# A change to a kernel

A Trainium2 kernel in raw Bass. Each change is traced through the code before it is run; then its result is given, and at the end why.

## The inputs

The reference program's inputs, by name, type and shape:

~~~text
x: float32 [64, 128, 128]
ctx_1024: float32 [64, 77, 128]
mask_BxS2_ik1: int32 [64, 77]
L0_attn_Wq: float32 [128, 128]
L0_attn_Wk: float32 [128, 128]
L0_attn_Wv: float32 [128, 128]
L0_attn_Wo: float32 [128, 128]
L0_xattn_Wq: float32 [128, 128]
L0_xattn_bq: float32 [128]
L0_xattn_Wk: float32 [128, 128]
L0_xattn_bk: float32 [128]
L0_xattn_Wv: float32 [128, 128]
L0_xattn_bv: float32 [128]
L0_xattn_Wo: float32 [128, 128]
L0_xattn_bo: float32 [128]
L0_ffn_W_r: float32 [128, 128]
L0_ffn_W_k: float32 [128, 128]
L0_ffn_W_v: float32 [128, 128]
L0_ffn_mu_r: float32 [128]
L0_ffn_mu_k: float32 [128]
~~~

## The kernel

This version passes the check below. Parts that the changes do not touch are left out, as marked.

~~~python
from contextlib import ExitStack
import concourse.bass as bass
from concourse import mybir
F32 = mybir.dt.float32
BF16 = mybir.dt.bfloat16
I32 = mybir.dt.int32
ALU = mybir.AluOpType
ACT = mybir.ActivationFunctionType
AX_X = mybir.AxisListType.X
P = 128
BATCH, T, D = 64, 128, 128
TC = 77
H, DH = 16, 8
G = H // 2
QB = 4
NQ = BATCH // QB
NT, NC = QB * T, QB * TC
WIN = 64
HALF = T // 2
SCALE = float(DH) ** -0.5
EPS = 1e-5
MASKED = -1e30
MASK_WEIGHT = -100.0
QPART = (0, 1, 2, 0, 1, 0)
KPART = (0, 0, 0, 1, 1, 2)
NSTACK = 2 * len(QPART) * DH
SHIFT_SELF = NSTACK
BIAS_CROSS = NSTACK
SHIFT_CROSS = NSTACK + 3
ST_SLOT = (0, 1, 0, 1, 0, 0, 0, 0)
def decoder_layer(nc, x, ctx, mask, wq, wk, wv, wo, cwq, cbq, cwk, cbk, cwv, cbv, cwo, cbo,
# ... lines 32 to 35 left out
    def scratch(name, shape):
        return nc.dram_tensor(name, shape, BF16).ap()
# ... lines 38 to 43 left out
    with ExitStack() as stack:
        def sb(name, shape, dt=F32):
            return stack.enter_context(nc.sbuf_tensor(name, shape, dt))
        def sem(name):
            return stack.enter_context(nc.semaphore(name))
# ... lines 49 to 72 left out
        x_in = sb("x_in", [P, QB, D])
# ... lines 74 to 84 left out
        q_stack = sb("q_stack", [P, 2, G, QB, T], BF16)
# ... lines 86 to 89 left out
        max_hi = sb("max_hi", [G * QB, 2, T], BF16)
        max_mid = sb("max_mid", [G * QB, 2, T], BF16)
# ... lines 92 to 103 left out
        cq_stack = sb("cq_stack", [P, 2, G, QB, T], BF16)
# ... lines 105 to 108 left out
        cmax_hi = sb("cmax_hi", [2 * G * QB, T], BF16)
        cmax_mid = sb("cmax_mid", [2 * G * QB, T], BF16)
# ... lines 111 to 121 left out
        score = [stack.enter_context(nc.psum_tensor(f"score{n}", [P, 1024], F32)) for n in range(2)]
        sums = [stack.enter_context(nc.psum_tensor(f"sums{n}", [P, 4, T], F32)) for n in range(2)]
        proj = [stack.enter_context(nc.psum_tensor(f"proj{n}", [P, 512], F32)) for n in range(2)]
# ... lines 125 to 147 left out
        xnT_made = sem("xnT_made")
# ... lines 149 to 169 left out
        max_hi_ready = sem("max_hi_ready")
        max_mid_ready = sem("max_mid_ready")
        shift_in = sem("shift_in")
# ... lines 173 to 197 left out
        cv_ready = sem("cv_ready")
# ... lines 199 to 206 left out
        cmax_hi_ready = sem("cmax_hi_ready")
        cmax_mid_ready = sem("cmax_mid_ready")
        cshift_in = sem("cshift_in")
        csT_made = sem("csT_made")
        cexp_done = sem("cexp_done")
        cpv_done = sem("cpv_done")
        cden_ready = sem("cden_ready")
# ... lines 214 to 229 left out
        def schedule(eng, step):
            step(-1, False, False, False, True)
            step(0, False, False, True, True)
            step(1, False, True, True, True)
            step(2, True, True, True, True)
            with eng.Fori(3, NQ - 1) as s:
                step(s, True, True, True, True)
            step(NQ - 1, True, True, True, False)
            step(NQ, True, True, False, False)
            step(NQ + 1, True, False, False, False)
        def later(q):
            return not isinstance(q, int) or q > 0
        @block.sync
        def _(sp):
            for n, w in enumerate((wq, wk, wv, wo, cwq, cwk, cwv, cwo, fwr, fwk, fwv)):
                sp.dma_start(w_raw[:, n, :], w).then_inc(w_in, 16)
            for n, b in enumerate((cbq, cbk, cbv)):
                sp.dma_start(bias_rows[:, n, :], b.rearrange("(o d) -> o d", o=1)).then_inc(small_in, 16)
            for n, m in enumerate((mu_r, mu_k)):
                sp.dma_start(mu[:, n:n + 1], m.rearrange("(d o) -> d o", o=1)).then_inc(small_in, 16)
            sp.dma_start(cbo_wide[:, :], cbo.partition_broadcast(P)).then_inc(small_in, 16)
            sp.dma_start(mask_in[:, :], mask.rearrange("(n b) s -> n (b s)", b=QB)).then_inc(mask_loaded, 16)
            sp.wait_ge(zeros_made, 4)
            for r in range(4):
                sp.dma_start(cq_stack[BIAS_CROSS:BIAS_CROSS + 3, r // 2, 4 * (r % 2):4 * (r % 2) + 4]
                             .rearrange("p g b q -> p (g b q)"),
                             ck_stack[BIAS_CROSS:BIAS_CROSS + 3]
# ... lines 257 to 261 left out
            def store_parts(parts, scr, stored):
                for a in range(2):
                    sp.dma_start(scr[a].rearrange("p d g t -> (d g) p t"),
                                 parts[HALF * a:HALF * a + HALF]).then_inc(stored, 16)
            def stack_queries(scr, dst, stacked):
                rows = dst.rearrange("p a g b q -> p a (g b q)")
                for a in range(2):
                    for c, n in ((0, 3), (3, 2), (5, 1)):
                        r = 48 * a + DH * c
                        sp.dma_start(rows[r:r + DH * n, a, :],
                                     scr[a, 0:n].rearrange("p d g t -> (p d) (g t)")).then_inc(stacked, 16)
            def store_key_rows(parts, scr, stored):
                for a in range(2):
                    for c, part in enumerate(KPART):
                        if part == 0 and c or part == 1 and KPART[c - 1] == 1:
                            continue
                        n = KPART.count(part)
                        sp.dma_start(scr[a, c:c + n].rearrange("c d g t -> (d g) c t"),
                                     parts[HALF * a:HALF * a + HALF, part:part + 1, :]
                                     .to_broadcast([HALF, n, parts.shape[2]])).then_inc(stored, 16)
            def stack_keys(scr, dst, stacked):
                rows = dst.rearrange("p g b k -> p (g b k)")
                for a in range(2):
                    sp.dma_start(rows[48 * a:48 * a + 48, :],
                                 scr[a].rearrange("c d g t -> (c d) (g t)")).then_inc(stacked, 16)
            def step(s, tail, back, body, head):
                t, u, n = s - 2, s - 1, s + 1
                if head:
                    if body:
                        sp.wait_ge(ln_out[0], QB * n)
                        sp.wait_ge(x_kept, n)
                    sp.dma_start(x_in[:, :, :], x_quads[n] if isinstance(s, int) else x_quads[1:][s])\
                        .then_inc(x_loaded, 16)
                if body:
                    if later(s):
                        sp.wait_ge(ctxT_made, s)
                    sp.dma_start(ctx_in[:, :, :], ctx_quads[s]).then_inc(ctx_loaded, 16)
                if tail:
                    sp.wait_ge(y_ready, t + 1)
                    sp.dma_start(out_quads[t], y_out[:, :, :]).then_inc(y_stored, 16)
                if head:
                    sp.wait_ge(q_lo, n + 1)
                    store_parts(q_parts[:, :, :], q_scr, q_stored)
                    sp.wait_ge(k_lo, n + 1)
                    store_key_rows(k_parts[:, :, :], k_scr, k_stored)
                    if body:
                        sp.wait_ge(sT_made, 8 * s + 8)
                    else:
                        sp.wait_ge(zeros_made, 4)
                    sp.wait_ge(q_stored, 32 * n + 32)
                    stack_queries(q_scr, q_stack[:, :, :, :, :], q_stacked)
                    sp.wait_ge(k_stored, 96 * n + 96)
                    stack_keys(k_scr, k_stack[:, :, :, :], k_stacked)
                if body:
                    sp.wait_ge(ck_lo, s + 1)
                    store_key_rows(ck_parts[:, :, :], ck_scr, ck_stored)
                    sp.wait_ge(cq_lo, s + 1)
                    store_parts(cq_parts[:, :, :], cq_scr, cq_stored)
                    if back:
                        sp.wait_ge(csT_made, 8 * u + 8)
                    else:
                        sp.wait_ge(ones_rows, 64)
                        sp.wait_ge(bias_stored, 16 * G)
                    sp.dma_start(ck_stack[BIAS_CROSS:BIAS_CROSS + 3].rearrange("p g b k -> p (g b k)"),
                                 bias_quads[s]).then_inc(cbias_in, 16)
                    sp.wait_ge(ck_stored, 96 * s + 96)
                    stack_keys(ck_scr, ck_stack[:, :, :, :], ck_stacked)
                    sp.wait_ge(cq_stored, 32 * s + 32)
                    stack_queries(cq_scr, cq_stack[:, :, :, :, :], cq_stacked)
            schedule(sp, step)
            sp.wait_ge(y_stored, 16 * NQ)
        @block.gpsimd
        def _(pool):
            nc.gpsimd.memset(ident[:, :], 0.0).then_inc(ident_zero, 1)
# ... lines 336 to 346 left out
            def rstd_of(n, q):
                pool.wait_ge(ln_moments[n], 7 * q + 7)
                pool.wait_ge(ln_out[n], QB * q)
                nc.gpsimd.tensor_tensor(rstd[n][:, :], var_eps[n][:, :], neg_half[:, :], ALU.pow)\
                    .then_inc(ln_rstd[n], 1)
            def low_part(parts, rest, left, mid, lo, stored, count, q):
                if later(q):
                    pool.wait_ge(stored, count * q)
                pool.wait_ge(left, q + 1)
                pool.wait_ge(mid, q + 1)
                nc.gpsimd.tensor_tensor(parts[:, 2, :], rest[:, :], parts[:, 1, :], ALU.subtract)\
                    .then_inc(lo, 1)
            def step(s, tail, back, body, head):
                t, u, n = s - 2, s - 1, s + 1
                if head:
                    rstd_of(0, n)
                if tail:
# ... lines 364 to 374 left out
                if body:
                    rstd_of(1, s)
                if head:
                    low_part(q_parts, q_rest, q_left, q_mid, q_lo, q_stored, 32, n)
                    low_part(k_parts, k_rest, k_left, k_mid, k_lo, k_stored, 96, n)
# ... lines 380 to 394 left out
        def _(act):
            act.wait_ge(w_turned, 2)
            for n in (CQ, CK, CV, CO, FR, FK, FV):
                src = proj[(n - CQ) // 4][:, P * ((n - CQ) % 4):P * ((n - CQ) % 4) + P]
                if n in (CQ, CK):
                    nc.scalar.activation(wT[:, n, :].rearrange("p (a d g) -> p a d g", a=2, d=DH),
                                         src.rearrange("p (g a d) -> p a d g", a=2, d=DH), ACT.Copy,
                                         scale=SCALE if n == CQ else 1.0).then_inc(w_ready, 1)
                else:
                    nc.scalar.activation(wT[:, n, :], src, ACT.Copy, scale=0.5 if n == FV else 1.0)\
                        .then_inc(w_ready, 1)
            def high_part(parts, src, made, stored, count, hi, q, bias=None):
                act.wait_ge(made, q + 1)
                if later(q):
                    act.wait_ge(stored, count * q)
                if bias is None:
                    nc.scalar.activation(parts[:, 0, :], src, ACT.Copy).then_inc(hi, 1)
                else:
                    nc.scalar.activation(parts[:, 0, :], src, ACT.Identity, bias=bias).then_inc(hi, 1)
            def mid_part(parts, rest, left, mid, q):
                act.wait_ge(left, q + 1)
                nc.scalar.activation(parts[:, 1, :], rest[:, :], ACT.Copy).then_inc(mid, 1)
            def step(s, tail, back, body, head):
                t, u, n = s - 2, s - 1, s + 1
                def exp_self(k):
                    act.wait_ge(sT_made, 8 * s + k + 1)
                    if k >= 2:
                        act.wait_ge(pv_done, 8 * s + k - 1)
                    elif later(s):
                        act.wait_ge(pv_done, 8 * s)
                    nc.scalar.activation(probs[:, k % 2].rearrange("p g a q -> p (g a q)"),
                                         score[ST_SLOT[k]][:, :], ACT.Exp).then_inc(exp_done, 1)
                def exp_cross(k):
                    act.wait_ge(csT_made, 8 * u + k + 1)
                    if k >= 2:
                        act.wait_ge(cpv_done, 8 * u + k - 1)
                    elif later(u):
                        act.wait_ge(cpv_done, 8 * u)
                    nc.scalar.activation(cprobs[0:TC, k % 2].rearrange("p g a q -> p (g a q)"),
                                         score[k % 2][0:TC, :], ACT.Exp).then_inc(cexp_done, 1)
                if body:
                    for k in range(3):
# ... lines 437 to 458 left out
                        act.wait_ge(y_gated_ready, t)
                    nc.scalar.activation(gate_tanh[:, :], proj[1][:, :], ACT.Tanh, scale=0.5)\
                        .then_inc(gate_tanh_ready, 1)
                if body:
                    exp_self(6)
                    exp_self(7)
                if back:
                    act.wait_ge(cmaxT_made, u + 1)
                    if later(u):
                        act.wait_ge(cmax_mid_ready, u)
                        act.wait_ge(cshift_in, 64 * u)
                    nc.scalar.activation(cmax_f[:, :], proj[1][0:2 * G * QB, 0:T], ACT.Copy)\
                        .then_inc(cmax_f_ready, 1)
                    act.wait_ge(cmax_f_ready, u + 1)
                    nc.scalar.activation(cmax_hi[:, :], cmax_f[:, :], ACT.Copy).then_inc(cmax_hi_ready, 1)
                    act.wait_ge(cmax_hi_ready, u + 1)
                    for a in range(2):
                        act.dma_start(cq_stack[SHIFT_CROSS + 2 * a:SHIFT_CROSS + 2 * a + 1, a]
                                      .rearrange("o g b q -> o (g b) q"),
                                      cmax_hi[32 * a:32 * a + 32, :]).then_inc(cshift_in, 16)
                    act.wait_ge(cmax_mid_ready, u + 1)
                    for a in range(2):
                        act.dma_start(cq_stack[SHIFT_CROSS + 2 * a + 1:SHIFT_CROSS + 2 * a + 2, a]
                                      .rearrange("o g b q -> o (g b) q"),
                                      cmax_mid[32 * a:32 * a + 32, :]).then_inc(cshift_in, 16)
                if head:
                    act.wait_ge(xnT_made, n + 1)
                    if later(n):
                        act.wait_ge(v_made, n)
                    nc.scalar.activation(xnT[:, :], proj[1][:, :], ACT.Copy).then_inc(xnT_ready, 1)
                    act.wait_ge(x_loaded, 16 * n + 16)
                    if body:
                        act.wait_ge(x1_ready, s + 1)
                    nc.scalar.activation(x_res[:, :, :], x_in[:, :, :], ACT.Copy).then_inc(x_kept, 1)
                    high_part(q_parts, proj[0][:, :], q_made, q_stored, 32, q_hi, n)
                    high_part(k_parts, proj[1][:, :], k_made, k_stored, 96, k_hi, n)
                    mid_part(q_parts, q_rest, q_left, q_mid, n)
                    mid_part(k_parts, k_rest, k_left, k_mid, n)
                if back:
                    for k in range(4):
# ... lines 499 to 517 left out
                    mid_part(cq_parts, cq_rest, cq_left, cq_mid, s)
                if back:
                    exp_cross(6)
                if head:
                    act.wait_ge(maxT_made, n + 1)
                    if later(n):
                        act.wait_ge(max_mid_ready, n)
                        act.wait_ge(shift_in, 64 * n)
                    for i in range(2):
                        nc.scalar.activation(max_f[:, :, HALF * i:HALF * i + HALF],
                                             proj[0][32 * i:32 * i + 32, 0:T]
                                             .rearrange("p (a q) -> p a q", a=2), ACT.Copy)\
                            .then_inc(max_f_ready, 1)
                    act.wait_ge(max_f_ready, 2 * n + 2)
                    nc.scalar.activation(max_hi[:, :, :], max_f[:, :, :], ACT.Copy).then_inc(max_hi_ready, 1)
                    act.wait_ge(max_hi_ready, n + 1)
                    for a in range(2):
                        act.dma_start(q_stack[SHIFT_SELF + 2 * a:SHIFT_SELF + 2 * a + 1, a]
                                      .rearrange("o g b q -> o (g b) q"),
                                      max_hi[:, a, :]).then_inc(shift_in, 16)
                    act.wait_ge(max_mid_ready, n + 1)
                    for a in range(2):
                        act.dma_start(q_stack[SHIFT_SELF + 2 * a + 1:SHIFT_SELF + 2 * a + 2, a]
                                      .rearrange("o g b q -> o (g b) q"),
                                      max_mid[:, a, :]).then_inc(shift_in, 16)
                if back:
                    exp_cross(7)
            act.wait_ge(bias_ready, 3)
            schedule(act, step)
        @block.vector
        def _(dve):
            nc.vector.memset(q_stack[:, :, :, :, :], 0.0).then_inc(zeros_made, 1)
            nc.vector.memset(cq_stack[:, :, :, :, :], 0.0).then_inc(zeros_made, 1)
            nc.vector.memset(k_stack[:, :, :, :], 1.0).then_inc(zeros_made, 1)
            nc.vector.memset(ck_stack[:, :, :, :], 1.0).then_inc(zeros_made, 1)
            nc.vector.memset(v_heads[:, :, :, :], 0.0).then_inc(consts_made, 1)
            nc.vector.memset(cv_heads[:, :, :, :], 0.0).then_inc(consts_made, 1)
            nc.vector.memset(cprobs[:, :, :, :, :], 0.0).then_inc(consts_made, 1)
            nc.vector.memset(mix_a[:, :, :, :], 0.0).then_inc(consts_made, 1)
            nc.vector.memset(head_ones[:, :, :], 0.0).then_inc(consts_made, 1)
# ... lines 558 to 609 left out
            dve.wait_ge(setup_dve, 10)
            def moments_of(n, src, q):
                for b in range(QB):
                    nc.vector.bn_stats(stats[n][:, b, :], src[:, b, :]).then_inc(ln_stats[n], 1)
                dve.wait_ge(ln_stats[n], QB * q + QB)
                if later(q):
# ... lines 616 to 627 left out
                nc.vector.tensor_tensor(var_eps[n][:, :], mo[:, 4], mo[:, 5], ALU.add).then_inc(ln_moments[n], 1)
            def norm_of(n, src, q, turned):
                dve.wait_ge(ln_rstd[n], q + 1)
                if later(q):
                    dve.wait_ge(turned, q)
                for b in range(QB):
                    nc.vector.tensor_scalar(xn[n][:, b, :], src[:, b, :], moments[n][:, 3, b:b + 1],
                                            rstd[n][:, b:b + 1], ALU.subtract, ALU.mult).then_inc(ln_out[n], 1)
            def rest_of(src, parts, rest, hi, lo, left, q, bias=None):
                dve.wait_ge(hi, q + 1)
                if later(q):
                    dve.wait_ge(lo, q)
                if bias is None:
                    nc.vector.tensor_tensor(rest[:, :], src, parts[:, 0, :], ALU.subtract).then_inc(left, 1)
                else:
                    nc.vector.scalar_tensor_tensor(out=rest[:, :], in0=src, scalar=bias, in1=parts[:, 0, :],
                                                   op0=ALU.add, op1=ALU.subtract).then_inc(left, 1)
            def spread(values, src, rows, made, pv, ready, q):
                dve.wait_ge(made, q + 1)
                if later(q):
                    dve.wait_ge(pv, 8 * q)
                for b in range(QB):
                    nc.vector.tensor_copy(v_diag(values, b, rows),
                                          src[0:rows, D * b:D * b + D].rearrange("p (g i d) -> p g i d", i=4, d=DH))\
                        .then_inc(ready, 1)
            def normalize(b, q, pv, inv, inv_ready, att, ready, used):
                dve.wait_ge(pv, 8 * q + 2 * b + 2)
                if b >= 2:
                    dve.wait_ge(ready, 4 * q + b - 1)
                elif later(q):
                    dve.wait_ge(ready, 4 * q)
                nc.vector.reciprocal(inv[:, b % 2, :], sums[b % 2][:, 1, :]).then_inc(inv_ready, 1)
                dve.wait_ge(inv_ready, 4 * q + b + 1)
                if later(q) and b == 0:
                    dve.wait_ge(used, q)
                nc.vector.tensor_tensor(att[:, b, :], sums[b % 2][:, 0, :], inv[:, b % 2, :], ALU.mult)\
                    .then_inc(ready, 1)
            def step(s, tail, back, body, head):
                t, u, n = s - 2, s - 1, s + 1
                def max_self(k):
                    dve.wait_ge(s_made, 6 * n + k + 1)
                    if k == 0 and later(n):
                        dve.wait_ge(maxT_made, n)
                    bb, kind = 2 * (k // 3), k % 3
                    if kind < 2:
                        nc.vector.tensor_reduce(neg_max[:, 1, :, bb + kind],
                                                score[k % 2][:, :].rearrange("p (g k) -> p g k", g=G),
                                                AX_X, ALU.max, negate=True).then_inc(max_taken, 1)
                    else:
                        nc.vector.tensor_reduce(neg_max[:, 0, :, bb:bb + 2].rearrange("p g b -> p b g"),
                                                score[k % 2][:, :].rearrange("p (b g k) -> p b g k", b=2, g=G),
                                                AX_X, ALU.max, negate=True).then_inc(max_taken, 1)
                def max_cross(k):
                    b, a = k // 2, k % 2
                    dve.wait_ge(cs_made, 8 * u + k + 1)
                    if k == 0 and later(u):
                        dve.wait_ge(cmaxT_made, u)
                    src = score[1][:, :].rearrange("p (n c) -> p n c", n=2)[:, :, 0:4 * TC]\
                        .rearrange("p n (i k) -> p n i k", k=TC)
                    nc.vector.tensor_reduce(cneg_max[:, a, :, b].rearrange("p (n i) -> p n i", n=2), src,
                                            AX_X, ALU.max, negate=True).then_inc(cmax_taken, 1)
                def normalize_self(b):
                    normalize(b, s, pv_done, den_inv, den_ready, attT, att_ready, o_made)
                def normalize_cross(b):
                    normalize(b, u, cpv_done, cden_inv, cden_ready, cattT, catt_ready, co_made)
                if body:
                    normalize_self(0)
                if head:
                    dve.wait_ge(x_loaded, 16 * n + 16)
                    moments_of(0, x_in, n)
                if tail:
                    dve.wait_ge(mix_part, 2 * t + 2)
                    if later(t):
                        dve.wait_ge(fk_made, t)
                        dve.wait_ge(fr_made, t)
                    for m in (1, 0):
                        nc.vector.scalar_tensor_tensor(out=mixed[:, m],
                                                       in0=proj[0][:, :].rearrange("p (b t) -> p b t", b=QB),
                                                       scalar=mu[:, m:m + 1], in1=mix_a[:, m],
                                                       op0=ALU.mult, op1=ALU.add).then_inc(mix_ready, 1)
                if body:
                    normalize_self(1)
                if back:
                    for k in range(4):
                        max_cross(k)
                if body:
                    normalize_self(2)
                if back:
                    max_cross(4)
                if tail:
                    dve.wait_ge(gate_tanh_ready, t + 1)
                    dve.wait_ge(fv_made, t + 1)
                    if later(t):
                        dve.wait_ge(y_ready, t)
                    nc.vector.scalar_tensor_tensor(out=y_gated[:, :], in0=gate_tanh[:, :], scalar=1.0,
                                                   in1=proj[0][:, :], op0=ALU.add, op1=ALU.mult)\
                        .then_inc(y_gated_ready, 1)
                if back:
                    max_cross(5)
                    max_cross(6)
                if head:
                    norm_of(0, x_in, n, xnT_made)
                if back:
                    max_cross(7)
                if body:
                    normalize_self(3)
                if back:
                    dve.wait_ge(cmax_hi_ready, u + 1)
                    nc.vector.tensor_tensor(cmax_mid[:, :], cmax_f[:, :], cmax_hi[:, :], ALU.subtract)\
                        .then_inc(cmax_mid_ready, 1)
                if body:
                    dve.wait_ge(o_made, s + 1)
                    if later(s):
                        dve.wait_ge(x1b_ready, s)
                        dve.wait_ge(ln_out[1], QB * s)
                    dve.wait_ge(x_kept, s + 1)
                    nc.vector.tensor_tensor(x1[:, :, :], proj[0][:, :].rearrange("p (b d) -> p b d", b=QB),
                                            x_res[:, :, :], ALU.add).then_inc(x1_ready, 1)
                    dve.wait_ge(x1_ready, s + 1)
                    moments_of(1, x1, s)
                if head:
                    rest_of(proj[0][:, :], q_parts, q_rest, q_hi, q_lo, q_left, n)
                    rest_of(proj[1][:, :], k_parts, k_rest, k_hi, k_lo, k_left, n)
                if body:
                    norm_of(1, x1, s, xcT_made)
                if head:
                    spread(v_heads, proj[0], P, v_made, pv_done, v_ready, n)
                if back:
                    normalize_cross(0)
                    normalize_cross(1)
                if body:
                    rest_of(proj[1][:, 0:NC], ck_parts, ck_rest, ck_hi, ck_lo, ck_left, s, bias_cols[:, 1:2])
                    rest_of(proj[0][:, :], cq_parts, cq_rest, cq_hi, cq_lo, cq_left, s, bias_cols[:, 0:1])
                if head:
                    max_self(0)
                if back:
                    normalize_cross(2)
                if head:
                    for k in range(1, 6):
                        max_self(k)
                    dve.wait_ge(max_hi_ready, n + 1)
                    nc.vector.tensor_tensor(max_mid[:, :, :], max_f[:, :, :], max_hi[:, :, :], ALU.subtract)\
                        .then_inc(max_mid_ready, 1)
                if back:
                    normalize_cross(3)
                    dve.wait_ge(co_made, u + 1)
                    dve.wait_ge(x1b_ready, u + 1)
                    if later(u):
                        dve.wait_ge(y_ready, u)
                        dve.wait_ge(ln_out[2], QB * u)
                    nc.vector.tensor_tensor(x2[:, :, :], proj[1][:, :].rearrange("p (b d) -> p b d", b=QB),
                                            x1b[:, :, :], ALU.add).then_inc(x2_ready, 1)
                    dve.wait_ge(x2_ready, u + 1)
                    moments_of(2, x2, u)
                if body:
                    spread(cv_heads, proj[0], TC, cv_made, cpv_done, cv_ready, s)
                if back:
                    norm_of(2, x2, u, xeT_made)
            def v_diag(heads, b, rows):
                flat = heads[0:rows, b].rearrange("p (g i) c -> p g (i c)", i=4)
                skew = bass.AP(tensor=flat.tensor, offset=flat.offset,
                               ap=[list(flat.ap[0]), [128, 4], [40, 4], [1, DH]])
                return skew
            schedule(dve, step)
        @block.tensor
        def _(pe):
# ... lines 794 to 810 left out
            pe.wait_ge(setup_dve, 8)
            def turn(dst, src, rows):
                for b in range(QB):
                    last = nc.tensor.transpose(dst[:, rows * b:rows * b + rows], src[0:rows, b, :],
                                               ident[0:rows, 0:rows])
                return last
            def score_max_self(k):
                bb, kind = 2 * (k // 3), k % 3
                dst = score[k % 2]
                if kind < 2:
                    b = bb + kind
                    for n in range(2):
                        nc.tensor.matmul(dst[:, 512 * n:512 * n + 512], pick_hi[:, :, :], band[:, :, :],
                                         start=True, stop=False)
                    for g in range(G):
                        for a in range(2):
                            last = nc.tensor.matmul(dst[HALF * a:HALF * a + HALF, T * g:T * g + T],
                                                    q_stack[0:NSTACK, a, g, b, HALF:T],
                                                    k_stack[0:NSTACK, g, b, :], start=False, stop=(g % 4 == 3))
                else:
                    for n in range(2):
                        nc.tensor.matmul(dst[:, 512 * n:512 * n + 512], pick_lo[:, :, :], band_lo[:, :, :],
                                         start=True, stop=False)
                        for g in range(G):
                            c = 512 * n + HALF * g
                            for a in range(2):
                                last = nc.tensor.matmul(dst[HALF * a:HALF * a + HALF, c:c + HALF],
                                                        q_stack[0:NSTACK, a, g, bb + n, 0:HALF],
                                                        k_stack[0:NSTACK, g, bb + n, 0:HALF],
                                                        start=False, stop=(g == G - 1))
                last.then_inc(s_made, 1)
            def attend(k, probs_in, values, ready, ready_value, done):
# ... lines 843 to 845 left out
                for a in range(2):
                    for g in range(4):
                        nc.tensor.matmul(dst[32 * g:32 * g + 32, 0, :], values[:, b, 4 * g + 2 * j + a, :],
                                         probs_in[:, k % 2, g, a, :], start=(j == 0 and a == 0),
                                         stop=(j == 1 and a == 1), tile_position=(0, 32 * g),
                                         skip_group_check=True)
                for a in range(2):
                    for g in range(4):
                        last = nc.tensor.matmul(dst[32 * g:32 * g + 32, 1, :], head_ones[:, 2 * j + a, :],
                                                probs_in[:, k % 2, g, a, :], start=False,
                                                stop=(j == 1 and a == 1), tile_position=(0, 32 * g),
                                                skip_group_check=True)
                last.then_inc(done, 1)
            def project_out(att, w, ready, q, dst, made):
                for b in range(QB):
                    pe.wait_ge(ready, QB * q + b + 1)
                    last = nc.tensor.matmul(dst[:, D * b:D * b + D], att[:, b, :], wT[:, w, :],
                                            start=True, stop=True)
                last.then_inc(made, 1)
            def step(s, tail, back, body, head):
                t, u, n = s - 2, s - 1, s + 1
                def self_slot(k):
                    if k == 0:
                        pe.wait_ge(q_stacked, 96 * n + 96)
                        pe.wait_ge(k_stacked, 32 * n + 32)
                    if k >= 2:
                        pe.wait_ge(max_taken, 6 * n + k - 1)
                    score_max_self(k)
                def cross_slot(k):
                    b, a = k // 2, k % 2
                    if k == 0:
                        pe.wait_ge(cq_stacked, 96 * u + 96)
                        pe.wait_ge(ck_stacked, 32 * u + 32)
                        pe.wait_ge(cbias_in, 16 * u + 16)
                    else:
                        pe.wait_ge(cmax_taken, 8 * u + k)
                    for g in range(G):
                        c = 512 * (g // 4) + TC * (g % 4)
                        last = nc.tensor.matmul(score[1][:, c:c + TC], cq_stack[0:SHIFT_CROSS, a, g, b, :],
                                                ck_stack[0:SHIFT_CROSS, g, b, :], start=True, stop=True)
                    last.then_inc(cs_made, 1)
                def self_scores(k):
                    b, j = k // 2, k % 2
                    dst = score[ST_SLOT[k]]
                    if 2 <= k < 5:
                        pe.wait_ge(exp_done, 8 * s + k - 1)
                    elif k >= 5:
                        pe.wait_ge(exp_done, 8 * s + k)
                    for m in range(2):
                        nc.tensor.matmul(dst[:, 512 * m:512 * m + 512], band[:, 0, :], ident_bf[:, :, :],
                                         start=True, stop=False)
                    for i in range(4):
                        g = 2 * i + j
                        last = nc.tensor.matmul(dst[:, 256 * i:256 * i + 256], k_stack[:, g, b, :],
                                                q_stack[:, :, g, b, :], start=False, stop=(i % 2 == 1))
                    last.then_inc(sT_made, 1)
                def attend_self(k):
                    if k >= 4 and k % 2 == 0:
                        pe.wait_ge(att_ready, 4 * s + k // 2 - 1)
                    attend(k, probs, v_heads, exp_done, 8 * s + k + 1, pv_done)
                def cross_scores(k):
                    b, j = k // 2, k % 2
                    if 2 <= k < 6:
                        pe.wait_ge(cexp_done, 8 * u + k - 1)
                    elif k >= 6 and head:
                        pe.wait_ge(max_taken, 6 * n + k - 1)
                    elif k >= 6:
                        pe.wait_ge(cexp_done, 8 * u + k - 1)
                    for i in range(4):
                        g = 2 * i + j
                        last = nc.tensor.matmul(score[k % 2][0:TC, 256 * i:256 * i + 256], ck_stack[:, g, b, :],
                                                cq_stack[:, :, g, b, :], start=True, stop=True)
                    last.then_inc(csT_made, 1)
                def attend_cross(k):
                    if k >= 4 and k % 2 == 0:
                        pe.wait_ge(catt_ready, 4 * u + k // 2 - 1)
                    attend(k, cprobs, cv_heads, cexp_done, 8 * u + k + 1, cpv_done)
                def mix_turn():
                    pe.wait_ge(ln_out[2], QB * t + QB)
                    if back:
                        pe.wait_ge(cv_ready, QB * s)
                    else:
                        pe.wait_ge(y_gated_ready, t)
                    turn(proj[0], xn[2], T).then_inc(xeT_made, 1)
                def mix_key():
                    pe.wait_ge(mix_ready, 2 * t + 2)
                    nc.tensor.matmul(proj[0][:, :], wT[:, FK, :], mixed[:, 1].rearrange("p b t -> p (b t)"),
                                     start=True, stop=True).then_inc(fk_made, 1)
                def mix_gate():
                    pe.wait_ge(x2_ready, t + 1)
                    for b in range(QB):
                        last = nc.tensor.matmul(proj[1][:, D * b:D * b + D], mixed[:, 0, b, :], wT[:, FR, :],
                                                start=True, stop=True)
                    last.then_inc(fr_made, 1)
                def mix_value():
                    pe.wait_ge(relu_ready, t + 1)
                    pe.wait_ge(k_act_ready, t + 1)
                    for b in range(QB):
                        last = nc.tensor.matmul(proj[0][:, D * b:D * b + D], k_act[:, b, :], wT[:, FV, :],
                                                start=True, stop=True)
                    last.then_inc(fv_made, 1)
                if body:
                    pe.wait_ge(shift_in, 64 * s + 64)
                    self_scores(0)
                    self_scores(1)
# ... lines 951 to 988 left out
                if body:
                    if tail:
                        pe.wait_ge(y_gated_ready, t + 1)
                    elif back:
                        pe.wait_ge(cv_ready, QB * s)
                    else:
                        pe.wait_ge(max_f_ready, 2)
                    project_out(attT, SO, att_ready, s, proj[0], o_made)
                if head:
                    pe.wait_ge(ln_out[0], QB * n + QB)
                    if back:
                        pe.wait_ge(cmax_f_ready, u + 1)
                    elif body:
                        pe.wait_ge(k_left, n)
                    turn(proj[1], xn[0], T).then_inc(xnT_made, 1)
                    pe.wait_ge(xnT_ready, n + 1)
                    if body:
                        pe.wait_ge(x1_ready, s + 1)
                    nc.tensor.matmul(proj[0][:, :], wT[:, SQ, :], xnT[:, :], start=True, stop=True)\
                        .then_inc(q_made, 1)
                    nc.tensor.matmul(proj[1][:, :], wT[:, SK, :], xnT[:, :], start=True, stop=True)\
                        .then_inc(k_made, 1)
                    pe.wait_ge(q_left, n + 1)
                    for b in range(QB):
                        last = nc.tensor.matmul(proj[0][:, D * b:D * b + D], xnT[:, T * b:T * b + T], wT[:, SV, :],
                                                start=True, stop=True)
                    last.then_inc(v_made, 1)
                if back:
                    pe.wait_ge(cshift_in, 64 * u + 64)
                    pe.wait_ge(cv_ready, QB * u + QB)
                    cross_scores(0)
                    cross_scores(1)
                    attend_cross(0)
                    cross_scores(2)
                    attend_cross(1)
                    cross_scores(3)
                if body:
                    pe.wait_ge(ctx_loaded, 16 * s + 16)
                    if head:
                        pe.wait_ge(k_left, n + 1)
                    else:
                        pe.wait_ge(cmax_f_ready, u + 1)
                    turn(proj[1], ctx_in, TC).then_inc(ctxT_made, 1)
                if back:
                    attend_cross(2)
                    cross_scores(4)
                if body:
                    pe.wait_ge(ln_out[1], QB * s + QB)
                    pe.wait_ge(x1_ready, s + 1)
                    if head:
                        pe.wait_ge(v_ready, QB * n + QB)
                    turn(proj[0], xn[1], T).then_inc(xcT_made, 1)
                if back:
                    attend_cross(3)
                    cross_scores(5)
                if body:
                    pe.wait_ge(ctxT_ready, s + 1)
                    nc.tensor.matmul(proj[1][:, 0:NC], wT[:, CK, :], ctxT[:, :], start=True, stop=True)\
                        .then_inc(ck_made, 1)
                if back:
                    attend_cross(4)
                if body:
                    pe.wait_ge(xcT_ready, s + 1)
                    nc.tensor.matmul(proj[0][:, :], wT[:, CQ, :], xcT[:, :], start=True, stop=True)\
                        .then_inc(cq_made, 1)
                if head:
                    self_slot(0)
                if back:
                    attend_cross(5)
                if head:
                    for k in range(1, 6):
                        self_slot(k)
                if back:
                    cross_scores(6)
                if head:
                    pe.wait_ge(max_taken, 6 * n + 6)
                    if body:
                        pe.wait_ge(cq_left, s + 1)
                    else:
                        pe.wait_ge(v_ready, QB)
                    nc.tensor.transpose(proj[0][:, 0:T], neg_max[:, :, :, :], ident[:, :]).then_inc(maxT_made, 1)
                if back:
                    cross_scores(7)
                    attend_cross(6)
                if body:
                    pe.wait_ge(cq_left, s + 1)
                    if head:
                        pe.wait_ge(max_f_ready, 2 * n + 2)
                    for b in range(QB):
                        last = nc.tensor.matmul(proj[0][0:TC, D * b:D * b + D], ctxT[:, TC * b:TC * b + TC],
                                                wT[:, CV, :], start=True, stop=True)
                    last.then_inc(cv_made, 1)
                if back:
                    attend_cross(7)
                    if body:
                        pe.wait_ge(ck_left, s + 1)
# ... lines 1085 to 1088 left out
_INS = ['x', 'ctx_1024', 'mask_BxS2_ik1', 'L0_attn_Wq', 'L0_attn_Wk', 'L0_attn_Wv', 'L0_attn_Wo',
        'L0_xattn_Wq', 'L0_xattn_bq', 'L0_xattn_Wk', 'L0_xattn_bk', 'L0_xattn_Wv', 'L0_xattn_bv',
        'L0_xattn_Wo', 'L0_xattn_bo', 'L0_ffn_W_r', 'L0_ffn_W_k', 'L0_ffn_W_v', 'L0_ffn_mu_r', 'L0_ffn_mu_k']
_OUTS = [((BATCH, T, D), 'float32')]
def kernel(**inputs):
# ... lines 1094 to 1099 left out
    for name in _INS:
        a = _np.ascontiguousarray(inputs[name])
        arrays[f"in_{name}_dram"] = a
        args.append(nc.dram_tensor(f"in_{name}_dram", a.shape, _mybir.dt.from_np(a.dtype), kind="ExternalInput").ap())
    for i, (shape, dtype) in enumerate(_OUTS):
        dt = _mybir.dt.from_np(_np.dtype(dtype))
        args.append(nc.dram_tensor(f"out_{i}_dram", shape, dt, kind="ExternalOutput").ap())
# ... lines 1107 to 1111 left out
~~~

## The check

Each version is built for the chip and then run in the instruction-level simulator with its race detector on. The run must end, and the outputs must be finite and agree with the reference within bounds. A version can fail by a data race, a semaphore race, a deadlock, NaN or inf, wrong values, a read of memory that it has not written, or a refusal by the build. The simulator fills memory that was never written with NaN and refuses most reads of bytes that still belong to an earlier tile.

## Change 1, to the kernel above

~~~diff
--- before.py
+++ after.py
@@ -299,6 +299,14 @@
                 if tail:
                     sp.wait_ge(y_ready, t + 1)
                     sp.dma_start(out_quads[t], y_out[:, :, :]).then_inc(y_stored, 16)
+                if back:
+                    sp.wait_ge(cmax_mid_ready, u + 1)
+                    sp.wait_ge(cmax_hi_ready, u + 1)
+                    for a in range(2):
+                        for part, src in enumerate((cmax_hi, cmax_mid)):
+                            r = SHIFT_CROSS + 2 * a + part
+                            sp.dma_start(cq_stack[r:r + 1, a].rearrange("o g b q -> o (g b) q"),
+                                         src[32 * a:32 * a + 32, :]).then_inc(cshift_in, 16)
                 if head:
                     sp.wait_ge(q_lo, n + 1)
                     store_parts(q_parts[:, :, :], q_scr, q_stored)
@@ -317,6 +325,15 @@
                     store_key_rows(ck_parts[:, :, :], ck_scr, ck_stored)
                     sp.wait_ge(cq_lo, s + 1)
                     store_parts(cq_parts[:, :, :], cq_scr, cq_stored)
+                if head:
+                    sp.wait_ge(max_mid_ready, n + 1)
+                    sp.wait_ge(max_hi_ready, n + 1)
+                    for a in range(2):
+                        for part, src in enumerate((max_hi, max_mid)):
+                            r = SHIFT_SELF + 2 * a + part
+                            sp.dma_start(q_stack[r:r + 1, a].rearrange("o g b q -> o (g b) q"),
+                                         src[:, a, :]).then_inc(shift_in, 16)
+                if body:
                     if back:
                         sp.wait_ge(csT_made, 8 * u + 8)
                     else:
@@ -471,16 +488,6 @@
                         .then_inc(cmax_f_ready, 1)
                     act.wait_ge(cmax_f_ready, u + 1)
                     nc.scalar.activation(cmax_hi[:, :], cmax_f[:, :], ACT.Copy).then_inc(cmax_hi_ready, 1)
-                    act.wait_ge(cmax_hi_ready, u + 1)
-                    for a in range(2):
-                        act.dma_start(cq_stack[SHIFT_CROSS + 2 * a:SHIFT_CROSS + 2 * a + 1, a]
-                                      .rearrange("o g b q -> o (g b) q"),
-                                      cmax_hi[32 * a:32 * a + 32, :]).then_inc(cshift_in, 16)
-                    act.wait_ge(cmax_mid_ready, u + 1)
-                    for a in range(2):
-                        act.dma_start(cq_stack[SHIFT_CROSS + 2 * a + 1:SHIFT_CROSS + 2 * a + 2, a]
-                                      .rearrange("o g b q -> o (g b) q"),
-                                      cmax_mid[32 * a:32 * a + 32, :]).then_inc(cshift_in, 16)
                 if head:
                     act.wait_ge(xnT_made, n + 1)
                     if later(n):
@@ -530,16 +537,6 @@
                             .then_inc(max_f_ready, 1)
                     act.wait_ge(max_f_ready, 2 * n + 2)
                     nc.scalar.activation(max_hi[:, :, :], max_f[:, :, :], ACT.Copy).then_inc(max_hi_ready, 1)
-                    act.wait_ge(max_hi_ready, n + 1)
-                    for a in range(2):
-                        act.dma_start(q_stack[SHIFT_SELF + 2 * a:SHIFT_SELF + 2 * a + 1, a]
-                                      .rearrange("o g b q -> o (g b) q"),
-                                      max_hi[:, a, :]).then_inc(shift_in, 16)
-                    act.wait_ge(max_mid_ready, n + 1)
-                    for a in range(2):
-                        act.dma_start(q_stack[SHIFT_SELF + 2 * a + 1:SHIFT_SELF + 2 * a + 2, a]
-                                      .rearrange("o g b q -> o (g b) q"),
-                                      max_mid[:, a, :]).then_inc(shift_in, 16)
                 if back:
                     exp_cross(7)
             act.wait_ge(bias_ready, 3)
@@ -708,8 +705,13 @@
                 if body:
                     normalize_self(1)
                 if back:
-                    for k in range(4):
-                        max_cross(k)
+                    max_cross(0)
+                    max_cross(1)
+                if head:
+                    norm_of(0, x_in, n, xnT_made)
+                if back:
+                    max_cross(2)
+                    max_cross(3)
                 if body:
                     normalize_self(2)
                 if back:
@@ -725,9 +727,6 @@
                 if back:
                     max_cross(5)
                     max_cross(6)
-                if head:
-                    norm_of(0, x_in, n, xnT_made)
-                if back:
                     max_cross(7)
                 if body:
                     normalize_self(3)
@@ -759,12 +758,11 @@
                     rest_of(proj[1][:, 0:NC], ck_parts, ck_rest, ck_hi, ck_lo, ck_left, s, bias_cols[:, 1:2])
                     rest_of(proj[0][:, :], cq_parts, cq_rest, cq_hi, cq_lo, cq_left, s, bias_cols[:, 0:1])
                 if head:
-                    max_self(0)
+                    for k in range(6):
+                        max_self(k)
                 if back:
                     normalize_cross(2)
                 if head:
-                    for k in range(1, 6):
-                        max_self(k)
                     dve.wait_ge(max_hi_ready, n + 1)
                     nc.vector.tensor_tensor(max_mid[:, :, :], max_f[:, :, :], max_hi[:, :, :], ALU.subtract)\
                         .then_inc(max_mid_ready, 1)
@@ -1008,16 +1006,18 @@
                         .then_inc(q_made, 1)
                     nc.tensor.matmul(proj[1][:, :], wT[:, SK, :], xnT[:, :], start=True, stop=True)\
                         .then_inc(k_made, 1)
+                if back:
+                    pe.wait_ge(cshift_in, 64 * u + 64)
+                    pe.wait_ge(cv_ready, QB * u + QB)
+                    cross_scores(0)
+                    cross_scores(1)
+                if head:
                     pe.wait_ge(q_left, n + 1)
                     for b in range(QB):
                         last = nc.tensor.matmul(proj[0][:, D * b:D * b + D], xnT[:, T * b:T * b + T], wT[:, SV, :],
                                                 start=True, stop=True)
                     last.then_inc(v_made, 1)
                 if back:
-                    pe.wait_ge(cshift_in, 64 * u + 64)
-                    pe.wait_ge(cv_ready, QB * u + QB)
-                    cross_scores(0)
-                    cross_scores(1)
                     attend_cross(0)
                     cross_scores(2)
                     attend_cross(1)
@@ -1052,14 +1052,11 @@
                     nc.tensor.matmul(proj[0][:, :], wT[:, CQ, :], xcT[:, :], start=True, stop=True)\
                         .then_inc(cq_made, 1)
                 if head:
-                    self_slot(0)
-                if back:
+                    for k in range(6):
+                        self_slot(k)
+                if back:
+                    cross_scores(6)
                     attend_cross(5)
-                if head:
-                    for k in range(1, 6):
-                        self_slot(k)
-                if back:
-                    cross_scores(6)
                 if head:
                     pe.wait_ge(max_taken, 6 * n + 6)
                     if body:
~~~

### Trace

1. The hunks in order.
 - SP, `back`: four cross shift DMAs into `cq_stack` rows `SHIFT_CROSS..+3`, waiting on `cmax_mid_ready` and `cmax_hi_ready`, incrementing `cshift_in`.
 - SP, `head`: four self shift DMAs into `q_stack`, waiting on `max_mid_ready` and `max_hi_ready`, incrementing `shift_in`; the `body` block is split around them.
 - ACT: both groups of shift DMAs and their hi/mid waits removed.
 - DVE: `norm_of(0, ...)` moves from after `max_cross(6)` to after `max_cross(1)`; `max_cross(7)` stays last.
 - DVE: all six `max_self` now precede `normalize_cross(2)`.
 - PE: `cross_scores(0)` and `(1)`, with the waits on `cshift_in` and `cv_ready`, move before the V projection.
 - PE: `self_slot(0..5)` then `cross_scores(6)` now precede `attend_cross(5)`; banks of `score[0]`, `score[1]`.

2. Shift counts. Each group is 2 values of `a` times 2 parts, 4 DMAs, 64 per step. PE waits `shift_in` at `64 * s + 64` and `cshift_in` at `64 * u + 64`; both need every DMA of the round. For n = 0 the rows come out as 96, 97, 98, 99 (NSTACK = 2·6·8 = 96), for cross 99..102. These are the rows that ACT wrote, with the same hi/mid assignment. Sources `cmax_hi[32a:32a+32, :]` and `max_hi[:, a, :]` are [32, 128] against 1 × 32 × 128. All are bf16 in SBUF and DRAM-free, so no cast arises on SP.

3. Can SP overwrite shift rows still being read? For `q_stack`, the same step's SP stream first waits `sT_made >= 8 * s + 8`, so self scores of s have read the rows; at s = -1 it waits `zeros_made >= 4`. For `cq_stack`, the read of round u-1 ends at `csT_made = 8u`; SP step s-1 waited `8 * (u - 1) + 8 = 8u` before its stacking. At s = 1, u = 0, the zero fill was awaited. At s = NQ the SP wait in step NQ-1 serves. Closed.

4. Can the sources be overwritten early? ACT still waits `cshift_in` at `64 * u` before `cmax_f` and `cmax_hi`, and DVE writes `cmax_mid` only after `cmax_hi_ready` of u+1. `max_hi` and `max_mid` follow the same way from `shift_in` at `64 * n`. The next round's increments come after these waits through hi/mid readiness, so a count cannot be met by the wrong round. The removed ACT waits protected only the removed DMAs; the `max_f_ready` and `cmax_f_ready` waits remain.

5. Does SP now block itself? In a middle step, say s = 5 (t = 3, u = 4, n = 6), SP waits `y_ready >= 4`, then `cmax_mid_ready >= 5`. The latter needs `max_cross(7)`, `normalize_self(3)` and ACT's hi copy, none of which uses a later SP transfer of step 5. The producer of `y_ready` is in the left-out Pool lines; DVE makes `y_gated_ready` before `max_cross(5)`, which is consistent. SP then stacks q and k for n = 6, stores ck and cq, and waits `max_mid_ready >= 7`. That needs the self slots, already supplied with `q_stacked` and `k_stacked`. The delayed `cq_stacked`, `ck_stacked` and `cbias_in` are needed by PE in the next step's `cross_slot(0)`. No cycle in the printed lines. At s = -1 the chain is the same without cross work.

6. `norm_of(0)` earlier on DVE. It reads `x_in`, `moments[0]` and `rstd[0]`. Its wait `ln_rstd[0] >= n + 1` is met by Pool's first action in the step, which follows `moments_of(0)` earlier on DVE. `xnT_made >= n` is from the previous step. The next `x_in` load waits `ln_out[0]` and `x_kept`. The move closes.

7. PE `cross_scores(0)` and `(1)` before V. The banks of `score[0]` were last read by self exponentials; `project_out` before it waits `att_ready` to 4s+4, which needs `pv_done = 8s+8` and thus all eight exponentials. `score[1]` was last read by `max_cross(7)`, which precedes the `cmax` chain that leads to `cshift_in`. V uses `proj[0]`, a different bank, and its wait on `q_left` needs ACT and DVE work independent of it. In step NQ there is no `head`, and the order reduces to the old one.

8. DVE maxima before `normalize_cross(2)`. With PE now issuing self slots 0..5, `cross_scores(6)`, `attend_cross(5)`, DVE `max_self(5)` needs `s_made = 6n+6`, and PE slot 5 needs `max_taken = 6n+4`. Then `cross_scores(6)` waits `max_taken >= 6n+5`; `normalize_cross(2)` waits `cpv_done >= 8u+6`, from `attend_cross(5)`. All these progress, so the matched moves on DVE and PE avoid a deadlock. `exp_cross(6)` needs `cpv_done >= 8u+5`, given by `attend_cross(4)` earlier.

9. Are the score banks free when the self slots write? `self_slot(0)` writes `score[0]`; `exp_cross(4)` last read it. `attend_cross(4)` runs earlier and passes `cexp_done` value `8 * u + k + 1` = 8u+5 to `attend`. The head of `attend` is left out, but its printed matmuls consume `probs_in`, so that argument is its wait. Bank 0 is guarded.

10. `self_slot(1)` writes all of `score[1]` by `dst[:, 512 * n:512 * n + 512]`. The last user is `cross_scores(5)`, read by `exp_cross(5)` through `score[k % 2][0:TC, :]`. Is that read awaited? In the old order `attend_cross(5)` stood between slot 0 and slot 1, and carried `cexp_done >= 8u+6`. In the new order slots 0 and 1 run back to back. The waits in `self_slot` are `if k == 0` (`q_stacked`, `k_stacked`) and `if k >= 2` (`max_taken`); k = 1 has none. With u = 4, n = 6, PE has seen `cexp_done >= 37` but not 38.

11. Could another wait cover it? `q_stacked` and `k_stacked` come from q and k parts that ACT finishes before `exp_cross(0)`, and from `sT_made`. `max_taken` first matters at slot 2. The last ACT-derived wait before the slots is `xcT_ready >= s + 1`, ahead of the CQ matmul. The ACT lines holding the xcT copy and `exp_cross(5)` are left out. Only if `exp_cross(5)` precedes that copy would the FIFO of ACT help. PE issues the xcT transpose before `cross_scores(5)`, so a copy that follows its source would precede `exp_cross(5)`, and the wait would not cover it. This point is not settled by printed text, but the only printed guard has been moved.

12. Consequence. PE writes and ACT reads the same banks in partitions 0..76, covering quadrants 0 to 2, with nothing ordering them. The Trainium skill, on the PSUM page, says that two engines on one bank and quadrant at once are a collision and are not arbitrated. First instance: s = 1, the first step with `back` and `head` (u = 0, n = 2), at `cexp_done` 5 against the needed 6.

13. Remaining places. `cross_scores(6)` reuses `score[0]` after `max_taken >= 6n+5`, so `max_self(4)` has read it. `cross_scores(7)` has 6n+6. `attend_cross(5)` continues the `sums[0]` group of `attend_cross(4)`; self slots do not touch `sums`. These close.

14. Weighing. The SP move and the DVE reorder hold on counts and on reuse. The fault is the lost `cexp_done >= 8u+6` ahead of `self_slot(1)`, a PSUM write against `exp_cross(5)`. It stands unless the left-out ACT order happens to supply an edge. The forecast is a data race on `score[1]`.

Verdict before the run: it fails with a data race (chance of passing: 27 in 100).

### Result

The version failed with a data race.

~~~text
PsumBankConflict: PSUM bank conflict (core 0): PE WRITE(score1) and the earlier Activation READ(score1) both use PSUM bank 2, partitions 0-31, and nothing orders them: the earlier instruction is Activation instruction #63 and engine PE is only synchronized with Activation instructions through #62.
Prior Instruction I-824 : ACT Activation wait:S[cpv_done]>=4 out=[dt.float32@cprobs_set+1024:[[2048, 77], [1, 1024]]] in=[dt.float32@score1_set:[[1024, 77], [1, 1024]], 0, 1, 0] func=ActivationFunctionType.Exp  update:S[cexp_done]++1
Current Instruction I-3338 :  PE Matmult out=[dt.float32@score1_set:[[1024, 128], [1, 512]]] in=[dt.bfloat16@band_set:[[512, 128], [1, 512]], dt.bfloat16@pick_hi_set:[[128, 128], [1, 128]]] start_tensor_calc=True stop_tensor_calc=False tile_size=(128, 128) tile_position=(0, 0) 
~~~

## Trying a fix

Steps 10 to 12 already found this fault. The prior read is `exp_cross(5)` at u = 0, since its `cpv_done` value 4 is 8u + k - 1; the write with `pick_hi` and `band` is `self_slot(1)`. Activation #63 is that exponential, and PE is ordered only through #62.

~~~diff
--- before.py
+++ after.py
@@ -867,4 +867,6 @@
                         pe.wait_ge(q_stacked, 96 * n + 96)
                         pe.wait_ge(k_stacked, 32 * n + 32)
+                    if k == 1 and back:
+                        pe.wait_ge(cexp_done, 8 * u + 6)
                     if k >= 2:
                         pe.wait_ge(max_taken, 6 * n + k - 1)
~~~

The wait puts `exp_cross(5)` before `self_slot(1)`, at the place where `attend_cross(5)` formerly supplied it. That exponential needs only `cross_scores(5)` and `attend_cross(3)`, both issued earlier on PE, so no printed cycle arises; the seventh increment needs `cross_scores(6)`, after the wait. The remaining risk is a second fault in the SP shift transfers or a cycle through left-out Pool or ACT lines. Printed counts hold, so passing is likelier than not. Chance of passing: 85 in 100.

The patched version passed the check.

The patched version passed the check, which confirms the missing edge; it was not run on a chip. The wait cures the fault: `exp_cross(5)` itself raises the count. It holds back slot 1, and what PE issues behind it, until that exponential is done; all moves of the change stay, none tested alone. The forecast's "needs only" holds for the two semaphore waits: earlier Activation instructions, some left out, also come first. That `attend_cross(5)` "formerly supplied it" is likely, since the head of `attend` is left out.

## Why change 1 failed

A write into PSUM that reuses a buffer has to be ordered after the last read of the same bank and quadrant by another engine. Before the change `attend_cross(5)` stood between slots 0 and 1, and likely waited there for the sixth exponential.

The Trainium skill's PSUM page says that two engines on one bank and quadrant at once raise an error and corrupt reads, so a chip is exposed whenever timing overlaps; a PE write that comes first simply destroys the scores.

The trace in hindsight. Step 10 decided it, and step 12 named the first instance rightly.

Steps 5, 7, 9, 10, 11 and 13 leaned on left-out lines, among them the Pool producer of `y_ready`, the wait at the head of `attend` (steps 7, 9 and 10), the place of the xcT copy in the Activation order, and the choice of `sums` buffer in `attend`. The result settles step 11's doubt: no earlier wait covers the read. The PE order that step 11 argued from could not show this alone, since it does not fix whether Activation makes the xcT copy before or after `exp_cross(5)`. The patched version keeps every hunk of the change, and its pass agrees with steps 2 to 8 in the simulator; no hunk was tested alone, and nothing there is shown on a chip.

To carry over. When a block that waits on another engine's count is moved behind writes to a PSUM buffer, check whether that wait was also the only order between that engine's last access to the buffer and the write.
